# A change to a kernel

A Trainium2 kernel in raw Bass. Each change is traced through the code before it is run; then its result is given, and at the end why.

## The inputs

The reference program's inputs, by name, type and shape:

~~~text
x: float32 [8, 128, 512]
ctx_4096: float32 [8, 128, 512]
fside_Bx32xSxS2_0: float32 [8, 32, 128, 128]
mask_BxSxS2_bk0: bool [8, 128, 128]
L0_attn_up_w: float32 [128, 512]
L0_attn_gate_w: float32 [128, 512]
L0_attn_local_point: float32 [128]
L0_attn_local_approx_output: float32 [512, 128]
L0_attn_fuse_weight: float32 [512, 128, 6]
L0_attn_discount_factor: float32 [6]
L0_attn_ffn_gate_w: float32 [1248, 512]
L0_attn_ffn_up_w: float32 [1248, 512]
L0_attn_ffn_down_w: float32 [512, 1248]
L0_xattn_Wq: float32 [512, 4096]
L0_xattn_Wk: float32 [512, 4096]
L0_xattn_Wv: float32 [512, 4096]
L0_xattn_Wo: float32 [4096, 512]
L0_ffn_W_org: float32 [512, 512]
L0_ffn_lora_down: float32 [8, 512, 64]
L0_ffn_lora_up: float32 [8, 64, 512]
L0_ffn_lora_keys: float32 [8, 128]
L0_ffn_Wq: float32 [128, 512]
L1_attn_qkv_w: float32 [12288, 512]
L1_attn_out_w: float32 [512, 4096]
L1_attn_gate_w: float32 [4096, 512]
L1_attn_norm_w: float32 [4096]
L1_xattn_Wq: float32 [512, 512]
L1_xattn_Wk: float32 [512, 128]
L1_xattn_Wv: float32 [512, 128]
L1_xattn_Wo: float32 [512, 512]
L1_ffn_weight_q3: int8 [8192, 12]
L1_ffn_weight_norm: float32 [8192, 1]
L1_ffn_bias: float32 [512]
~~~

## The kernel

This version passes the check below. Parts that the changes do not touch are left out, as marked.

~~~python
import numpy as np
import concourse.bass as bass
from concourse import mybir
from contextlib import ExitStack
FP32 = mybir.dt.float32
F32R = mybir.dt.float32r
I32 = mybir.dt.int32
U8 = mybir.dt.uint8
ACT = mybir.ActivationFunctionType
ALU = mybir.AluOpType
AX = mybir.AxisListType
P = 128
# ... lines 13 to 21 left out
HG = 16
# ... lines 23 to 26 left out
PJ_PER = dict(ln=B, taylor=4, ffn=FG * 8, l0x=HG * 16, l0f=8, l1a=HG * 20, l1xv=4, l1x=4 * KC, l1f=4)
PJ_ORDER = ["ln0", "taylor", "ffn", "ln1", "l0x", "ln2", "l0f", "ln3", "l1a", "l1xv", "ln4", "l1x", "l1f", "ln5"]
OU_PER = dict(taylor=B, ffn=FG * B, l0x=HG * B, l0f=2 * B, l1a=HG * B, l1x=B, l1f=B)
OU_ORDER = ["taylor", "ffn", "l0x", "l0f", "l1a", "l1x", "l1f"]
CONSTS_IN = ["identity", "local_point", "discount", "bias", "lora_keys", "lora_wq", "expert_rows", "norm_w",
             "one", "block_mask", "q3", "q3_norm"]
FFN_STEPS = [("F", 0), ("F", 1), ("O", 0), ("F", 2), ("O", 1), ("F", 3), ("O", 2), ("O", 3)]
L0X_STEPS = [("T", 0), ("F", 0), ("V", 0), ("T", 1), ("F", 1), ("O", 0), ("V", 1), ("T", 2), ("F", 2), ("O", 1),
             ("V", 2), ("T", 3), ("F", 3), ("O", 2), ("V", 3), ("F", 4), ("S", 0), ("O", 3), ("F", 5), ("F", 6),
             ("F", 7)]
L1A_STEPS = [("F", 0), ("V", 0), ("F", 1), ("O", 0), ("V", 1), ("F", 2), ("O", 1), ("V", 2), ("F", 3), ("O", 2),
             ("V", 3), ("F", 4), ("O", 3), ("F", 5), ("S", 0), ("F", 6), ("F", 7), ("F", 8), ("F", 9)]
def halves(engine, groups, half, tail=True):
    last = groups - 1
    half((0, 0), None)
    with engine.Fori(0, last) as i:
        half((i, 1), (i, 0))
        half((i + 1, 0), (i, 1))
    half((last, 1), (last, 0))
    if tail:
        half(None, (last, 1))
def pairs(engine, pair):
    pair(0, True, False)
    with engine.Fori(1, B // 2 - 1) as i:
        pair(i, False, False)
    pair(B // 2 - 1, False, True)
def starts(order, per):
    at, out = 0, {}
    for name in order:
        out[name] = at
        at += per["ln" if name[:2] == "ln" else name]
    return out
PJ = starts(PJ_ORDER, PJ_PER)
HI = starts(PJ_ORDER, {k: v if k in ("ln", "l1x", "l1f") else 2 if k == "l1xv" else 0 for k, v in PJ_PER.items()})
OU = starts(OU_ORDER, OU_PER)
SC = dict(l0x=0, l1a=HG * B, l1x=2 * HG * B)
PV = dict(l0x=0, l1a=HG * B, l1x=2 * HG * B)
TP = dict(l0x=0, l1x=HG * B)
SLOT = dict(
    taylor=[0] * 5,
    ffn=[1, 1, 1],
    l0x=[1 + FG, 1 + FG, 1 + FG, 1],
    l0f=[1 + FG + HG, 1 + FG + HG, 1 + FG + HG, 1 + HG, 1],
    l0f_up=2 + FG + HG,
    l1a=[3 + FG + HG, 2 + FG + HG, 2 + FG + HG, 2 + HG, 2],
    l1x=[3 + FG + 2 * HG, 2 + FG + 2 * HG, 2 + FG + 2 * HG, 2 + 2 * HG, 2 + HG],
    l1x_o=[3 + FG + 2 * HG, 3 + FG + 2 * HG],
)
def build(nc, a):
    ctx = ExitStack()
    with ctx:
        def sb(name, shape, dt=FP32):
            return ctx.enter_context(nc.sbuf_tensor(name, shape, dt))
        def psum(name):
            return ctx.enter_context(nc.psum_tensor(name, [P, 512], FP32))
        def sem(name):
            return ctx.enter_context(nc.semaphore(name))
        RAW = sb("raw", [P, NSLOT, PIECE])
        WH = sb("w_hi", [P, NSLOT, PIECE], F32R)
        WL = sb("w_lo", [P, NSLOT, PIECE], F32R)
        X = sb("x", [P, B, D])
        XTH = sb("xt_hi", [P, KC, T], F32R)
        XTL = sb("xt_lo", [P, KC, T], F32R)
        CH = sb("ctx_hi", [P, KC, T], F32R)
        CL = sb("ctx_lo", [P, KC, T], F32R)
        NA = 3840
        with ExitStack() as shared:
            QK = shared.enter_context(nc.sbuf_tensor("queries_keys", [P, 4, 512], FP32))
            VT = shared.enter_context(nc.sbuf_tensor("values", [P, HB, 256], FP32))
            TA = shared.enter_context(nc.sbuf_tensor("probs_turned", [P, 2, 256], FP32))
        AH = sb("act_hi", [P, NA], F32R)
        with ExitStack() as shared:
            SQ = shared.enter_context(nc.sbuf_tensor("sumsq", [P, B, 256], FP32))
            G = shared.enter_context(nc.sbuf_tensor("gate", [P, 2, 512], FP32))
        AL = sb("act_lo", [P, NA], F32R)
        with ExitStack() as shared:
            FS = shared.enter_context(nc.sbuf_tensor("side", [P, 2, HB, 2, S], FP32))
        KXH = sb("keys_hi", [P, 2, 512], F32R)
        KXL = sb("keys_lo", [P, 2, 512], F32R)
        with ExitStack() as shared:
            M = shared.enter_context(nc.sbuf_tensor("mask_bias", [P, B, S], FP32))
            MI = shared.enter_context(nc.sbuf_tensor("mask_int", [P, B, S // 4], I32))
# ... lines 109 to 118 stand in the diff
        BIAS = sb("bias", [P, D])
        Q3 = sb("q3_packed", [P, 4, 16 * 3], I32)
        QN = sb("q3_norm", [P, 4, 16])
        QT = sb("q3_tmp", [P, 4, 64], I32)
        QU = sb("q3_tmp2", [P, 4, 64], I32)
        QN2 = sb("q3_norm2", [P, 64])
        ST = sb("bn_stats", [P, B, 6])
        MV = sb("bn_mean_var", [P, B, 2])
        VE = sb("var_eps", [P, B])
        SD = sb("std", [P, B])
        RS = sb("rstd", [P, B])
        LP = sb("local_point", [P, 1])
        DC = sb("discount", [P, 6])
        CE = sb("coef_exp", [P, 6])
        MX = sb("row_max", [P, 4, 4])
        NM = sb("neg_max", [P, 4, 4])
        SU = sb("row_sum", [P, 4, 2])
        SM = sb("row_sum_min", [P, 2])
        RC = sb("row_recip", [P, 4 * GQ])
        KEYS = sb("lora_keys", [P, E])
        LQ = sb("lora_wq", [P, KC, P])
        SEL = sb("expert_rows", [E, KC, P])
        XM = sb("x_sum", [P, KC, B])
        XM2 = sb("x_sum_lo", [P, KC, B])
        XM3 = sb("x_sum_all", [P, KC, B])
        LQT = sb("lora_q", [P, B])
        LS = sb("lora_exp", [B, E])
        LSM = sb("lora_stats", [B, 4])
        LCO = sb("lora_coef", [B, E])
        LCT = sb("lora_coef_t", [E, B])
        LCR = sb("lora_coef_rows", [P, KC, B])
        NW = sb("norm_w", [P, 2 * HG])
        ONE = sb("one", [P, 1])
        BM = sb("block_mask", [P, GQ])
        SS = sb("mean_sq", [P, B])
        SSD = sb("mean_sq_std", [P, B])
        YR = sb("y_scale", [P, B])
        pj = [psum("pj0"), psum("pj1")]
        sc = [psum("sc0"), psum("sc1")]
        tp = psum("tp")
        pv = psum("pv")
        ou = [psum("ou0"), psum("ou1")]
        consts_in, x_in, fs_in, mask_in = sem("consts_in"), sem("x_in"), [sem("fs_in0"), sem("fs_in1")], sem("mask_in")
        dt_in, out_done = sem("dt_in"), sem("out_done")
        w_in = [sem(f"w_in{s}") for s in range(NSLOT)]
        ta_used = sem("ta_used")
        w_hi = [sem(f"w_hi{s}") for s in range(NSLOT)]
        w_ready = [sem(f"w_ready{s}") for s in range(NSLOT)]
        dve_gate = sem("dve_gate")
        c_in, c_hi, c_ready = [sem("c_in0"), sem("c_in1")], sem("c_hi"), sem("c_ready")
        passed = sem("passed")
        ln_stat, ln_aggr, ln_var, ln_std, ln_rstd, ln_x = (sem(n) for n in
            ("ln_stat", "ln_aggr", "ln_var", "ln_std", "ln_rstd", "ln_x"))
        pj_full, pj_hi, pj_done = sem("pj_full"), sem("pj_hi"), sem("pj_done")
        ou_full, x_done = sem("ou_full"), sem("x_done")
        sc_full, sc_done = sem("sc_full"), sem("sc_done")
        tp_full, pt_hi, tp_done = sem("tp_full"), sem("pt_hi"), sem("tp_done")
        pv_full, ct_hi, pv_done = sem("pv_full"), sem("ct_hi"), sem("pv_done")
        ce_ready, ta_d, ta_k, ta_t, ta_hi, ta_lo = (sem(n) for n in
            ("ce_ready", "ta_d", "ta_k", "ta_t", "ta_hi", "ta_lo"))
        ff_sg, ff_hi, ff_lo = (sem(n) for n in ("ff_sg", "ff_hi", "ff_lo"))
        m_ready, fm_ready = sem("m_ready"), [sem("fm_ready0"), sem("fm_ready1")]
        sx_nm, sx_exp, sx_sm, sx_rc, sx_pn = (sem(n) for n in ("sx_nm", "sx_exp", "sx_sm", "sx_rc", "sx_pn"))
        lf_sum, lf_pe, lf_v, lf_a, lf_hi, lf_lo = (sem(n) for n in
            ("lf_sum", "lf_pe", "lf_v", "lf_a", "lf_hi", "lf_lo"))
        la_ssq = sem("la_ssq")
        y_zero, la_sg, la_gt, la_sqa, la_gfhi, la_gflo = (
            sem(n) for n in ("y_zero", "la_sg", "la_gt", "la_sqa", "la_gfhi", "la_gflo"))
        la_ss, la_v, la_a, la_y = sem("la_ss"), sem("la_v"), sem("la_a"), sem("la_y")
        pads_zero, pad_ready, on_done, lx_pn = (sem(n) for n in ("pads_zero", "pad_ready", "on_done", "lx_pn"))
        kr_full, kr_hi, kr_lo, kx_ready, lx_max, lx_nm, lx_exp, lx_rc, lx_on = (sem(n) for n in
            ("kr_full", "kr_hi", "kr_lo", "kx_ready", "lx_max", "lx_nm", "lx_exp", "lx_rc", "lx_on"))
        dq, w_deq, bias_added = sem("dq"), sem("w_deq"), sem("bias_added")
        def f32(ap):
            return ap.bitcast(FP32)
        def wslot(t, s, cols):
            return t[:, s, :].rearrange("p (c n) -> p c n", n=cols)
        def wpair(t, slots, c, cols):
            return wslot(t, slots[c // 2], cols)[:, c % 2, :]
        def heads_of(which, h, j):
# ... lines 199 to 219 left out
        def part(t, j):
# ... lines 221 to 229 left out
        block = ctx.enter_context(nc.Block())
        CONSTS = [IDN[:], LP[:], DC[:], BIAS[:], KEYS[:], LQ[:], SEL[:], NW[:], ONE[:], BM[:], Q3[:], QN[:]]
        @block.sync
        def _(sp):
            def load(s, k, src):
                if not isinstance(k, int) or k > 0:
# ... lines 236 to 248 left out
            sp.dma_start(MI[:], a["mask"]).then_inc(mask_in, 16)
# ... lines 250 to 260 left out
            with sp.Fori(0, HG) as i:
# ... lines 262 to 270 left out
            with sp.Fori(0, HG) as i:
# ... lines 272 to 277 left out
            for n, s in enumerate(WO_SLOTS):
# ... lines 279 to 284 left out
        def _(pool):
# ... lines 286 to 316 left out
            def add_masks(i):
                for hf in range(2):
                    pool.wait_ge(fs_in[hf], i * 16 + 16)
                    for h in range(2):
                        pool.tensor_tensor(FS[:, hf, :, h, :], FS[:, hf, :, h, :], M[:, hf * HB:(hf + 1) * HB, :],
                                           ALU.add).then_inc(fm_ready[hf], 1)
            for s, ahead in enumerate((6, 4, 0)):
# ... lines 324 to 326 left out
            with pool.Fori(1, HG) as i:
# ... lines 328 to 343 left out
            with pool.Fori(1, HG) as i:
                for s in (1, 2, 3, 0, 4):
                    split_lo(s, i + SLOT["l1a"][s])
            def both_heads(hf):
                at = slice(hf * HB, (hf + 1) * HB)
                pool.wait_ge(la_sqa, (HG - 1) * B + (hf + 1) * HB + 2)
                pool.tensor_tensor(SQ[:, at, 0:S], SQ[:, at, 0:S], SQ[:, at, S:2 * S], ALU.add).then_inc(la_ssq, 1)
# ... lines 351 to 357 left out
            for n, pads in enumerate(PADS):
# ... lines 359 to 366 left out
            def pair(i, first, last):
# ... lines 368 to 373 left out
                def block_keys(n, part):
                    t, kx = ((CH, KXH), (CL, KXL))[part]
                    if part == 0:
# ... lines 377 to 399 left out
        def _(pe):
# ... lines 401 to 405 left out
            def pj_free(n):
                if not isinstance(n, int) or n >= 2:
                    pe.wait_ge(pj_done, n - 1)
            def ou_free(n):
                if not isinstance(n, int) or n >= 2:
# ... lines 411 to 484 left out
            def l0x_half(now, before):
                for kind, n in L0X_STEPS:
                    if kind in "FS" and now:
                        i, hf = now
                    elif kind in "TVO" and before:
# ... lines 490 to 498 left out
                    elif kind == "F":
# ... lines 500 to 502 left out
                    elif kind == "S":
# ... lines 504 to 510 left out
                    elif kind == "T":
                        pe.wait_ge(sx_pn, t + 1)
                        pe.wait_ge(tp_done, t + 2)
                        for h in range(2):
                            last = pe.transpose(turned_probs(n)[:, h * S:(h + 1) * S],
                                                part(PR, n)[:, h * S:(h + 1) * S], IDN[:])
                        last.then_inc(tp_full, 1)
                    elif kind == "V":
# ... lines 519 to 536 left out
            halves(pe, HG, l0x_half)
# ... lines 538 to 580 left out
            def l1a_step(now, before, kind, n):
                if now if kind in "FS" else before:
# ... lines 583 to 592 left out
                    elif kind == "F":
# ... lines 594 to 596 left out
                    elif kind == "S":
# ... lines 598 to 604 left out
                    elif kind == "V":
# ... lines 606 to 609 left out
                        for h in range(2):
                            last = pe.matmul(pv[:, h * S:(h + 1) * S], VT[:, n, h * S:(h + 1) * S],
                                             part(PR, n)[:, h * S:(h + 1) * S], start=True, stop=True)
# ... lines 613 to 623 left out
            halves(pe, HG, l1a_half, tail=False)
# ... lines 625 to 640 left out
            def tail(kind, n):
                for k, m in L1A_STEPS:
                    if (k, m) == (kind, n):
                        l1a_step(None, (HG - 1, 1), kind, n)
# ... lines 645 to 671 left out
            pe.wait_ge(pv_done, PV["l1a"] + HG * B + 1)
# ... lines 673 to 682 left out
            def pair(i, first, last):
# ... lines 684 to 729 left out
                for m in range(16):
# ... lines 731 to 738 left out
                    if m == 12:
                        if first:
                            for n, s in enumerate(WO_SLOTS):
# ... lines 742 to 767 left out
        def _(act):
# ... lines 769 to 814 left out
            def l0x_half(now, before):
                for kind, n in L0X_STEPS:
                    if kind in "FS" and now:
                        i, hf = now
                    elif kind in "TVO" and before:
# ... lines 820 to 823 left out
                    def exps(j):
                        act.wait_ge(sx_nm, i * B + (hf * HB + j + 9))
                        for h in range(2):
                            p = part(PR, j)[:, h * S:(h + 1) * S]
# ... lines 828 to 841 left out
                    elif kind == "O":
# ... lines 843 to 845 left out
                    elif kind == "S":
                        exps(0)
                        exps(1)
                    elif kind == "T":
# ... lines 850 to 855 left out
            halves(act, HG, l0x_half)
# ... lines 857 to 872 left out
            def l1a_step(now, before, kind, n):
                if now if kind in "FS" else before:
# ... lines 875 to 883 left out
                    elif kind == "F":
                        m, bank = nth(PJ["l1a"], i, 20, hf * 10 + n)
                        act.wait_ge(pj_full, m + 1)
                        if n in (4, 5):
                            if not isinstance(i, int) or i or hf:
# ... lines 889 to 897 left out
                    elif kind == "V":
# ... lines 899 to 904 left out
            halves(act, HG, l1a_half, tail=False)
# ... lines 906 to 916 left out
            for n in range(HB):
                l1a_step(None, (HG - 1, 1), "V", n)
                l1a_step(None, (HG - 1, 1), "O", n)
# ... lines 920 to 935 left out
            for n, s in enumerate(WO_SLOTS):
# ... lines 937 to 952 left out
                    act.wait_ge(tp_full, n + 1)
                    act.wait_ge(pv_full, i * 16 + (PV["l1x"] + m - 1))
                    act.activation(AH[:, PT1 + bank * 512:PT1 + (bank + 1) * 512], tp[:], ACT.Copy).then_inc(pt_hi, 1)
                def heads(bb):
                    act.wait_ge(pv_full, i * 16 + (PV["l1x"] + 8 * bb + 8))
                    act.wait_ge(ou_full, i * 2 + (OU["l1x"] + bb))
                    act.activation(AH[:, ON1:ON1 + 512], (pv, ou[1])[bb % 2][:], ACT.Copy).then_inc(lx_on, 1)
                if first:
                    for c in range(KC):
                        queries(c)
                    exps(0)
                for m in range(16):
                    if not (last and m == 15):
                        exps(m + 1)
                    if m == 0 and not first:
                        queries(3)
                    if m in (10, 12, 14) and not last:
                        queries(KC + (m - 10) // 2)
                    if not (first and m == 0):
                        turned_hi(m - 1)
                    if m == 2 and not first:
                        heads(-1)
                    if m == 10:
                        heads(0)
                if last:
                    turned_hi(15)
                    heads(1)
            pairs(act, pair)
            for c in range(KC):
                fill = nth(PJ["l1f"], 0, 0, c)
                hi(fill, wpair(WH, L1F_SLOTS, c, 512), pj[fill[1]][:])
            layer_norm(5)
        @block.vector
        def _(dve):
            def lo(fill, hi_at, dst, src, hi_part, scale=None):
                dve.wait_ge(pj_hi, hi_at + 1)
                if scale is None:
                    dve.tensor_tensor(dst, src, f32(hi_part), ALU.subtract).then_inc(pj_done, 1)
                else:
                    dve.scalar_tensor_tensor(dst, src, scale, f32(hi_part), ALU.mult, ALU.subtract).then_inc(pj_done, 1)
            def add_output(n, bank, dst):
                dve.wait_ge(ou_full, n + 1)
                dve.tensor_tensor(dst, dst, ou[bank][:], ALU.add).then_inc(x_done, 1)
            def add_output_b(n, bank, b):
                add_output(n, bank, X[:, b, :])
            def add_last(n, bank, b):
                add_output(n, bank, X[:, b, :])
                dve.wait_ge(x_done, n + 1)
                dve.bn_stats(ST[:, b, :], X[:, b, :]).then_inc(ln_stat, 1)
            def layer_norm(l):
                if l:
                    dve.wait_ge(x_done, OU[{1: "l0x", 2: "l0f", 3: "l1a", 5: "l1f"}[l]])
                if l == 0:
                    for b in range(B):
                        dve.bn_stats(ST[:, b, :], X[:, b, :]).then_inc(ln_stat, 1)
                deviation(l)
                normed(l)
            def deviation(l):
                dve.wait_ge(ln_stat, B * (l + 1))
                for b in range(B):
                    last = dve.bn_aggr(MV[:, b, :], ST[:, b, :])
                last.then_inc(ln_aggr, 1)
                dve.wait_ge(ln_aggr, l + 1)
                dve.tensor_scalar(VE[:], MV[:, :, 1], EPS, None, ALU.add).then_inc(ln_var, 1)
            def normed(l, between=None):
                dve.wait_ge(ln_std, l + 1)
                dve.reciprocal(RS[:], SD[:]).then_inc(ln_rstd, 1)
                dve.wait_ge(ln_rstd, l + 1)
                def turned(b):
                    n, bank = nth(PJ[f"ln{l}"], 0, 0, b)
                    at = (slice(None), slice(None), slice(b * S, (b + 1) * S))
                    lo((n, bank), HI[f"ln{l}"] + b, XTL[at], pj[bank][:].rearrange("p (c s) -> p c s", c=KC), XTH[at])
                for b in range(B):
                    if b >= 2:
                        dve.wait_ge(pj_full, PJ[f"ln{l}"] + b - 1)
                    dve.tensor_scalar(PR[:, b % 2, :], X[:, b, :], MV[:, b, 0:1], RS[:, b:b + 1],
                                      ALU.subtract, ALU.mult).then_inc(ln_x, 1)
                    if b == 1 and between:
                        between()
                    if b >= 2:
# ... lines 1033 to 1066 stand in the diff
                dve.wait_ge(w_deq, 3 * part + 2)
                dve.tensor_tensor(wg, wg, norm[:, g].unsqueeze(2).broadcast_to((P, 16, 32)), ALU.subtract).then_inc(w_deq, 1)
            dve.sem_inc(sc_done, 2)
            dve.sem_inc(tp_done, 2)
            dve.sem_inc(pv_done, 1)
            dve.sem_inc(sx_nm, B)
            dve.sem_inc(la_sqa, 2)
            dve.sem_inc(on_done, 1)
            dve.wait_ge(x_in, 32)
            dve.wait_ge(ce_ready, 1)
            layer_norm(0)
            def taylor_outputs(hf):
                for b in range(HB):
                    dve.wait_ge(ou_full, OU["taylor"] + hf * HB + b + 1)
                    xb = X[:, hf * HB + b, :]
                    dve.tensor_tensor(xb, xb, taylor_banks[hf][b][:], ALU.add).then_inc(x_done, 1)
            for hf in range(2):
                up, delta, keep = TY[0], TY[1], TY[2]
                n0, bank0 = nth(PJ["taylor"], 0, 0, 2 * hf)
                dve.wait_ge(pj_full, n0 + 1)
                if hf:
                    dve.wait_ge(ta_lo, TAYLOR)
                dve.tensor_copy(up, pj[bank0][:]).then_inc(ta_t, 1)
                dve.wait_ge(pj_full, n0 + 2)
                dve.wait_ge(ta_t, hf * TAYLOR + 1)
                dve.tensor_scalar(delta, pj[1 - bank0][:], LP[:], None, ALU.subtract).then_inc(ta_d, 1)
                dve.wait_ge(ta_d, hf + 1)
                dve.tensor_scalar(keep, delta, -2.5, None, ALU.is_ge).then_inc(pj_done, 1)
                dve.wait_ge(pj_done, n0 + 1)
                dve.scalar_tensor_tensor(keep, delta, 2.5, keep, ALU.is_le, ALU.mult).then_inc(pj_done, 1)
                if hf:
                    taylor_outputs(0)
                for m in range(TAYLOR):
                    if m + 1 < TAYLOR:
                        src, dst = TY[3 * (m % 2)], TY[3 * ((m + 1) % 2)]
                        dve.wait_ge(ta_t, hf * TAYLOR + m + 1)
                        if hf * TAYLOR + m:
                            dve.wait_ge(ta_lo, hf * TAYLOR + m)
                        if m + 1 == 5:
                            dve.tensor_tensor(dst, src, delta, ALU.mult).then_inc(ta_k, 1)
                            dve.wait_ge(ta_k, hf + 1)
                            dve.tensor_tensor(dst, dst, keep, ALU.mult).then_inc(ta_t, 1)
                        else:
                            dve.tensor_tensor(dst, src, delta, ALU.mult).then_inc(ta_t, 1)
                    dve.wait_ge(ta_hi, hf * TAYLOR + m + 1)
                    if m:
                        dve.scalar_tensor_tensor(grp(AL, m), TY[3 * (m % 2)], CE[:, m - 1:m], f32(grp(AH, m)),
                                                 ALU.mult, ALU.subtract).then_inc(ta_lo, 1)
                    else:
                        dve.tensor_tensor(grp(AL, m), TY[0], f32(grp(AH, m)), ALU.subtract).then_inc(ta_lo, 1)
                if hf:
                    taylor_outputs(1)
            def ffn_half(now, before):
                def chunk_lo(i, hf, j):
                    dve.wait_ge(ff_hi, i * 4 + (2 * hf + j + 1))
                    g = 2 * hf + j
                    dve.tensor_tensor(grp(AL, g), HF[j], f32(grp(AH, g)), ALU.subtract).then_inc(ff_lo, 1)
                for kind, f in FFN_STEPS:
                    if kind == "F" and now:
                        i, hf = now
                        j = f // 2
                        n, bank = nth(PJ["ffn"], i, 8, hf * 4 + f)
                        if f % 2 == 0:
                            dve.wait_ge(ff_sg, i * 4 + (2 * hf + j + 1))
                            dve.wait_ge(pj_done, n)
                            dve.tensor_tensor(HF[j], pj[bank][:], SG, ALU.mult).then_inc(pj_done, 1)
                            if j:
                                chunk_lo(i, hf, 0)
                        else:
                            dve.wait_ge(pj_full, n + 1)
                            dve.wait_ge(pj_done, n)
                            dve.tensor_tensor(HF[j], HF[j], pj[bank][:], ALU.mult).then_inc(pj_done, 1)
                    if kind == "O" and before:
                        if now and f == 2:
                            chunk_lo(*now, 1)
                        i, hf = before
                        m, bank = nth(OU["ffn"], i, B, hf * HB + f)
                        (add_last if isinstance(i, int) and i == FG - 1 else add_output_b)(m, bank, hf * HB + f)
                if now and not before:
                    chunk_lo(*now, 1)
            halves(dve, FG, ffn_half)
            dve.wait_ge(mask_in, 16)
# ... lines 1149 to 1155 stand in the diff
                    dve.wait_ge(fm_ready[hf], i * 2 + 2)
                    dve.wait_ge(sc_full, i * B + (hf * HB + 2 * (j // 2) + 2))
                    dve.sem_inc(dve_gate, 1)
                    for h in range(2):
                        last = dve.tensor_tensor_reduce(
                            out=part(PR, j)[:, h * S:(h + 1) * S], in0=score(j)[:, h * S:(h + 1) * S],
                            in1=FS[:, hf, j, h, :], scale=1.0, scalar=-3e38, op0=ALU.add, op1=ALU.max,
                            accum_out=MX[:, j, h:h + 1])
                    last.then_inc(sc_done, 1)
                    dve.wait_ge(sc_done, t + 3)
                    dve.tensor_scalar(NM[:, j, 0:2], MX[:, j, 0:2], -1.0, MASKED / 10,
                                      ALU.mult, ALU.min).then_inc(sx_nm, 1)
                def normalise(i, hf, j):
                    t = i * B + (hf * HB + j)
                    dve.wait_ge(sx_exp, t + 1)
                    dve.tensor_scalar(SM[:], SU[:, j, :], 1e-30, None, ALU.max).then_inc(sx_sm, 1)
                    dve.wait_ge(sx_sm, t + 1)
                    dve.reciprocal(RC[:, 0:2], SM[:]).then_inc(sx_rc, 1)
                    dve.wait_ge(sx_rc, t + 1)
                    p = part(PR, j).rearrange("p (h s) -> p h s", h=2)
                    dve.tensor_tensor(p, p, RC[:, 0:2].unsqueeze(2).broadcast_to((P, 2, S)), ALU.mult).then_inc(sx_pn, 1)
                for kind, n in L0X_STEPS:
                    if kind in "FS" and now:
                        i, hf = now
                    elif kind in "TVO" and before:
                        i, hf = before
                        t = i * B + (hf * HB + n)
                    else:
                        continue
                    if kind == "F":
                        if n in (5, 6):
                            biased_max(i, hf, n - 3)
                    elif kind == "S":
                        biased_max(i, hf, 0)
                        biased_max(i, hf, 1)
                        normalise(i, hf, 0)
                    elif kind == "T":
                        if n + 1 < HB:
                            normalise(i, hf, n + 1)
                    elif kind == "V":
                        dve.wait_ge(ct_hi, t + 1)
                        dve.tensor_tensor(tile_b(AL), pv[:, 0:256], f32(tile_b(AH)), ALU.subtract).then_inc(pv_done, 1)
                    else:
                        m, bank = nth(OU["l0x"], i, B, hf * HB + n)
                        (add_last if isinstance(i, int) and i == HG - 1 else add_output_b)(m, bank, hf * HB + n)
            halves(dve, HG, l0x_half)
            dve.wait_ge(pj_done, PJ["ln2"])
            layer_norm(2)
            dve.wait_ge(pj_done, PJ["ln2"] + B)
            for dst, t in ((XM, XTH), (XM2, XTL)):
                dve.tensor_reduce(dst[:].rearrange("p c b -> p (c b)"),
                                  f32(t[:]).rearrange("p c (b s) -> p (c b) s", b=B), axis=AX.X, op=ALU.add).then_inc(lf_sum, 1)
            dve.wait_ge(lf_sum, 2)
            dve.tensor_tensor(XM3[:], XM[:], XM2[:], ALU.add).then_inc(lf_sum, 1)
            for b in range(B):
                n, bank = nth(OU["l0f"], 0, 0, b)
                add_output(n, bank, X[:, b, :])
            dve.wait_ge(lf_pe, 1)
            dve.tensor_scalar(LQT[:], sc[0][:, 0:B], 1.0 / S, None, ALU.mult).then_inc(lf_v, 1)
            dve.wait_ge(lf_pe, 2)
            dve.tensor_reduce(LSM[:, 0:1], sc[1][0:B, 0:E], axis=AX.X, op=ALU.max).then_inc(lf_v, 1)
            dve.wait_ge(lf_v, 2)
            dve.tensor_scalar(LSM[:, 1:2], LSM[:, 0:1], -P ** -0.5, None, ALU.mult).then_inc(lf_v, 1)
            dve.wait_ge(lf_a, 1)
            dve.reciprocal(LSM[:, 3:4], LSM[:, 2:3]).then_inc(lf_v, 1)
            dve.wait_ge(lf_v, 4)
            dve.tensor_scalar(LCO[:], LS[:], LSM[:, 3:4], None, ALU.mult).then_inc(lf_v, 1)
            dve.wait_ge(lf_pe, 3)
            dve.tensor_copy(LCT[:], sc[0][0:E, 0:B]).then_inc(lf_v, 1)
            dve.wait_ge(lf_pe, 4)
            dve.tensor_copy(LCR[:].rearrange("p c b -> p (c b)"), sc[1][:, 0:KC * B]).then_inc(lf_v, 1)
            dve.wait_ge(lf_v, 7)
            for hf in range(2):
                for e in range(KC):
                    n, bank = nth(PJ["l0f"], 0, 0, hf * 4 + e)
                    dve.wait_ge(pj_full, n + 1)
                    dve.tensor_tensor(TY[bank].rearrange("p (b s) -> p b s", b=HB),
                                      pj[bank][:].rearrange("p (b s) -> p b s", b=HB),
                                      LCR[:, e, hf * HB:(hf + 1) * HB].unsqueeze(2).broadcast_to((P, HB, S)),
                                      ALU.mult).then_inc(pj_done, 1)
                    dve.wait_ge(lf_hi, hf * 4 + e + 1)
                    dve.tensor_tensor(grp(AL, e), TY[bank], f32(grp(AH, e)), ALU.subtract).then_inc(lf_lo, 1)
                for b in range(HB):
                    n, bank = nth(OU["l0f"], 0, 0, B + hf * HB + b)
                    add_last(n, bank, hf * HB + b)
            layer_norm(3)
            def l1a_half(now, before):
                for kind, n in L1A_STEPS:
                    l1a_step(now, before, kind, n)
                if not before:
                    dve.wait_ge(y_zero, 2)
            def l1a_step(now, before, kind, n):
                def decayed(i, hf, j):
                    t = i * B + (hf * HB + j)
                    if hf == 0 and j == 0:
                        dve.wait_ge(dt_in, i * 16 + 16)
                    dve.wait_ge(sc_full, i * B + (SC["l1a"] + hf * HB + 2 * (j // 2) + 2))
                    dve.tensor_tensor(part(PR, j), score(j), DT[:], ALU.mult).then_inc(sc_done, 1)
                if now if kind in "FS" else before:
                    if kind in "FS":
                        i, hf = now
                    else:
                        i, hf = before
                        t = i * B + (hf * HB + n)
                    if kind == "F":
                        m, bank = nth(PJ["l1a"], i, 20, hf * 10 + n)
                        dve.wait_ge(la_sg, m + (1 - PJ["l1a"]))
                        if n in (4, 5):
                            g = G[:, n - 4, :]
                            dve.tensor_scalar(g, g, NW[:, bass.ds(i * 2 + (n - 4), 1)], None, ALU.mult).then_inc(pj_done, 1)
                        else:
                            x = n if n < 4 else n - 2
                            dst = QK[:, n, :] if n < 4 else VT[:, n - 6, :]
                            w = dst.shape[1]
# ... lines 1270 to 1275 stand in the diff
                    elif kind == "V":
                        bank, b = n % 2, hf * HB + n
                        dve.wait_ge(pv_full, t + (PV["l1a"] + 1))
                        dve.tensor_tensor(GT[bank].rearrange("p (h s) -> p h s", h=2),
                                          pv[:, 0:256].rearrange("p (h s) -> p h s", h=2),
                                          G[:, :, n * S:(n + 1) * S], ALU.mult).then_inc(la_gt, 1)
                        dve.wait_ge(la_gfhi, t + 1)
                        dve.tensor_tensor(tile_b(AL), GT[bank], f32(tile_b(AH)), ALU.subtract).then_inc(la_gflo, 1)
                        dve.wait_ge(pv_done, t + (PV["l1a"] + 2))
                        dve.tensor_tensor(SQ[:, b, :], SQ[:, b, :], SQT[bank], ALU.add).then_inc(la_sqa, 1)
                    else:
                        m, bank = nth(OU["l1a"], i, B, hf * HB + n)
                        add_output(m, bank, Y[:, hf * HB + n, :])
            halves(dve, HG, l1a_half, tail=False)
            def mean_square(hf):
                at = slice(hf * HB, (hf + 1) * HB)
                dve.wait_ge(la_ss, hf + 1)
                dve.tensor_scalar(SS[:, at], tp[:, at], 1.0 / (2 * HG * P), EPS, ALU.mult, ALU.add).then_inc(la_v, 1)
            def scaled(hf):
                at = slice(hf * HB, (hf + 1) * HB)
                dve.wait_ge(la_a, hf + 1)
                dve.reciprocal(YR[:, at], SSD[:, at]).then_inc(la_v, 1)
            def add_scaled(b):
                dve.wait_ge(la_v, 2 * (b // HB) + 2)
                dve.scalar_tensor_tensor(X[:, b, :], Y[:, b, :], YR[:, b:b + 1], X[:, b, :],
                                         ALU.mult, ALU.add).then_inc(la_y, 1)
            def stats(b):
                dve.wait_ge(la_y, b + 1)
                dve.bn_stats(ST[:, b, :], X[:, b, :]).then_inc(ln_stat, 1)
            for n in range(HB):
                l1a_step(None, (HG - 1, 1), "V", n)
                if n == 1:
                    mean_square(0)
                    scaled(0)
                if n >= 2:
                    for b in (2 * n - 4, 2 * n - 3):
                        add_scaled(b)
                l1a_step(None, (HG - 1, 1), "O", n)
            for b in range(HB):
                stats(b)
            mean_square(1)
            scaled(1)
            for b in range(HB, B):
                add_scaled(b)
            for b in range(HB, B):
                stats(b)
            deviation(4)
            def keys_lo(hf):
                at = slice(hf * HALF, (hf + 1) * HALF)
                for m, bank in enumerate(key_banks[hf]):
                    dve.wait_ge(kr_hi, hf * KC + m + 1)
                    dve.tensor_tensor(CL[:, m, at], bank[:], f32(CH[:, m, at]), ALU.subtract).then_inc(kr_lo, 1)
            for f in range(2):
                fill = nth(PJ["l1xv"], 0, 0, 2 + f)
                at = slice(V1 + f * HALF, V1 + (f + 1) * HALF)
                lo(fill, HI["l1xv"] + f, AL[:, at], pj[fill[1]][:], AH[:, at])
            normed(4, lambda: keys_lo(0))
            keys_lo(1)
            def pair(i, first, last):
                def queries(f):
                    fill = nth(PJ["l1x"], i, KC, f)
                    lo(fill, i * KC + (HI["l1x"] + f), q1(AL, f % KC), pj[fill[1]][:, 0:256], q1(AH, f % KC))
                def row_max(m):
                    n, bank = nth(SC["l1x"], i, 16, m)
                    dve.wait_ge(sc_full, n + 1)
                    dve.tensor_reduce(MX[:, bank, :], sc[bank][:].rearrange("p (h s) -> p h s", h=GQ),
                                      axis=AX.X, op=ALU.max).then_inc(lx_max, 1)
                    dve.wait_ge(lx_max, i * 16 + (m + 1))
                    dve.tensor_scalar(NM[:, bank, :], MX[:, bank, :], -HD ** -0.5, None, ALU.mult).then_inc(lx_nm, 1)
                def row_recip(m):
                    dve.wait_ge(lx_exp, i * 16 + (m + 3))
                    at = slice(m % 2 * GQ, (m % 2 + 1) * GQ)
                    dve.reciprocal(RC[:, m % 4 * GQ:(m % 4 + 1) * GQ], SUMS[:, at]).then_inc(lx_rc, 1)
                def turned_lo(m):
                    n, bank = nth(0, i, 16, m)
                    dve.wait_ge(pt_hi, n + 1)
                    at = slice(PT1 + bank * 512, PT1 + (bank + 1) * 512)
                    dve.tensor_tensor(AL[:, at], tp[:], f32(AH[:, at]), ALU.subtract).then_inc(tp_done, 1)
                def heads(bb):
                    dve.wait_ge(lx_on, i * 2 + (bb + 1))
                    at = slice(ON1, ON1 + 512)
                    dve.tensor_tensor(AL[:, at], (pv, ou[1])[bb % 2][:], f32(AH[:, at]), ALU.subtract).then_inc(on_done, 1)
                def add(bb):
# ... lines 1359 to 1367 left out
                for m in range(16):
# ... lines 1369 to 1387 left out
                    if m == 6 and not first:
                        add(-1)
                    if m == 14:
                        add(0)
                if last:
# ... lines 1393 to 1395 left out
                    add(1)
# ... lines 1397 to 1401 left out
            for b in range(B):
                dve.tensor_tensor(X[:, b, :], X[:, b, :], BIAS[:], ALU.add).then_inc(bias_added, 1)
# ... lines 1404 to 1411 left out
def kernel(**inputs):
# ... lines 1413 to 1419 left out
    for m, t in enumerate(terms):
# ... lines 1421 to 1437 left out
    qkv = g[L1 + "qkv_w"].reshape(2 * HG, 3, P, D).transpose(1, 0, 2, 3).reshape(3, 2 * HG * P, D)
# ... lines 1439 to 1447 left out
    side = g["fside_Bx32xSxS2_0"].reshape(2, HB, HG, 2, S, S).transpose(2, 0, 4, 1, 3, 5).reshape(HG, 2, P, 1024)
# ... lines 1449 to 1453 left out
    decay = decay.reshape(HG, 2, P, S).transpose(0, 2, 1, 3).reshape(HG, P, 256)
    experts = (np.arange(E * R)[None, :] // R == np.arange(E)[:, None]).astype(np.float32)
    arrays = dict(
        x=g["x"], ctx_t=g["ctx_4096"].reshape(T, KC, P).transpose(1, 2, 0), side=side,
        mask=g["mask_BxSxS2_bk0"].view(np.int32).transpose(1, 0, 2),
# ... lines 1459 to 1463 left out
        norm_w=g[L1 + "norm_w"].reshape(2 * HG, P).T, one=np.ones((P, 1), np.float32),
# ... lines 1465 to 1477 left out
~~~

## The check

Each version is built for the chip and then run in the instruction-level simulator with its race detector on. The run must end, and the outputs must be finite and agree with the reference within bounds. A version can fail by a data race, a semaphore race, a deadlock, NaN or inf, wrong values, a read of memory that it has not written, or a refusal by the build. The simulator fills memory that was never written with NaN and refuses most reads of bytes that still belong to an earlier tile. The race detector takes semaphore waits and drains, with what follows from them, as order. Queue order serves between TensorE's matmuls and transposes, except in the row-tile case below; on another engine it does not order a compute instruction's write after an earlier compute instruction's read, whatever the distance. It also counts as data races, when nothing orders them, two engines on one PSUM bank and 32-partition quadrant, reads included; two matmuls from different row tiles of one tiling mode into one bank and quadrant; and two Pool instructions in which different Q7 cores both read or both write the same 16 partitions, the cores being counted from each operand's start partition. A wait on an engine's compute instruction covers its earlier compute instructions. Most reads of SBUF or PSUM bytes last written under another tensor's name are refused, padding included.

## Change 1, to the kernel above

~~~diff
--- before.py
+++ after.py
@@ -109,10 +109,9 @@
         with ExitStack() as shared:
             Y = shared.enter_context(nc.sbuf_tensor("y", [P, B, D], FP32))
         VP = sb("values_padded", [P, 2, PIECE], F32R)
-        with ExitStack() as shared:
-            QI = shared.enter_context(nc.sbuf_tensor("q3_int", [P, 4, 64, 3], I32))
         W3 = sb("w3", [P, 2 * PIECE])
         W8 = sb("w3_bytes", [P, 2 * PIECE], U8)
+        QI = sb("q3_int", [P, 4, 64, 3], I32)
         PR = sb("probs", [P, 4, 512])
         DT = sb("decay", [P, 256])
         IDN = sb("identity", [P, P])
@@ -1033,34 +1032,36 @@
                         turned(b - 2)
                 turned(B - 2)
                 turned(B - 1)
-            def unpack():
-                steps = [0]
-                def step(ins):
-                    steps[0] += 1
-                    ins.then_inc(dq, 1)
-                    dve.wait_ge(dq, steps[0])
-                SHR, SHL, AND, OR = ALU.logical_shift_right, ALU.logical_shift_left, ALU.bitwise_and, ALU.bitwise_or
-                step(dve.tensor_copy(QI[:], Q3[:].bitcast(U8).rearrange("p o (n k) -> p o n k", k=3)))
+            SHR, SHL, AND, OR = ALU.logical_shift_right, ALU.logical_shift_left, ALU.bitwise_and, ALU.bitwise_or
+            FIELDS = [((0, 0, 7),), ((0, 3, 7),), ((0, 6, 3), (1, 1, 2)), ((1, 1, 7),), ((1, 4, 7),),
+                      ((1, 7, 1), (2, 3, 1)), ((2, 2, 7),), ((2, 5, 7),)]
+            FIELD_END = [1 + sum(2 if len(f) == 1 else 4 for f in FIELDS[:v]) for v in range(9)]
+            def widen():
+                dve.tensor_copy(QI[:], Q3[:].bitcast(U8).rearrange("p o (n k) -> p o n k", k=3)).then_inc(dq, 1)
+                norm = QN[:].rearrange("p o g -> p (o g)")
+                dve.tensor_tensor(QN2[:], norm, norm, ALU.add)
+            def unpack(v):
+                n, field = FIELD_END[v], FIELDS[v]
                 byte = [QI[:, :, :, k] for k in range(3)]
-                fields = [((0, 0, 7),), ((0, 3, 7),), ((0, 6, 3), (1, 1, 2)), ((1, 1, 7),), ((1, 4, 7),),
-                          ((1, 7, 1), (2, 3, 1)), ((2, 2, 7),), ((2, 5, 7),)]
-                w = W8[:, :].rearrange("p (n v) -> p n v", v=8)
-                for v, field in enumerate(fields):
-                    k, shift, mask = field[0]
-                    step(dve.tensor_scalar(QT[:], byte[k], shift, mask, SHR, AND))
-                    if len(field) > 1:
-                        k, mask, shift = field[1]
-                        step(dve.tensor_scalar(QU[:], byte[k], mask, shift, AND, SHL))
-                        step(dve.tensor_tensor(QT[:], QT[:], QU[:], OR))
-                    step(dve.tensor_copy(w[:, :, v], QT[:].rearrange("p o n -> p (o n)")))
-                norm = QN[:].rearrange("p o g -> p (o g)")
-                step(dve.tensor_tensor(QN2[:], norm, norm, ALU.add))
+                k, shift, mask = field[0]
+                dve.wait_ge(dq, n)
+                dve.tensor_scalar(QT[:], byte[k], shift, mask, SHR, AND).then_inc(dq, 1)
+                if len(field) > 1:
+                    k, mask, shift = field[1]
+                    dve.tensor_scalar(QU[:], byte[k], mask, shift, AND, SHL).then_inc(dq, 1)
+                    dve.wait_ge(dq, n + 2)
+                    dve.tensor_tensor(QT[:], QT[:], QU[:], OR).then_inc(dq, 1)
+                dve.wait_ge(dq, FIELD_END[v + 1] - 1)
+                dve.tensor_copy(W8[:, :].rearrange("p (n v) -> p n v", v=8)[:, :, v],
+                                QT[:].rearrange("p o n -> p (o n)")).then_inc(dq, 1)
             def dequantise(part):
                 n = part * 512
                 at = slice(n, n + 512)
                 g = slice(n // 32, n // 32 + 16)
                 norm = QN[:].rearrange("p o g -> p (o g)")
                 wg = W3[:, at].rearrange("p (g n) -> p g n", n=32)
+                if part == 0:
+                    dve.wait_ge(dq, FIELD_END[8])
                 dve.tensor_scalar(W3[:, at], W8[:, at], 1.0 / 7.0, None, ALU.mult).then_inc(w_deq, 1)
                 dve.wait_ge(w_deq, 3 * part + 1)
                 dve.tensor_tensor(wg, wg, QN2[:, g].unsqueeze(2).broadcast_to((P, 16, 32)), ALU.mult).then_inc(w_deq, 1)
@@ -1149,7 +1150,6 @@
             dve.tensor_scalar(MF, MI[:].bitcast(U8).rearrange("p b s -> p (b s)"), -1.0, MASKED,
                               ALU.add, ALU.mult).then_inc(m_ready, 1)
             layer_norm(1)
-            unpack()
             def l0x_half(now, before):
                 def biased_max(i, hf, j):
                     t = i * B + (hf * HB + j)
@@ -1270,6 +1270,11 @@
                             dve.tensor_tensor(dst, F[:, x % 2, 0:w], pj[bank][:, 0:w], ALU.mult).then_inc(pj_done, 1)
                         if n in (6, 7):
                             decayed(i, hf, n - 4)
+                        if isinstance(i, int) and i == HG - 1:
+                            if n == 0:
+                                widen()
+                            elif n < 9:
+                                unpack(n - 1)
                     elif kind == "S":
                         decayed(i, hf, 0)
                         decayed(i, hf, 1)
~~~

### Trace

1. The hunks in order.
 - Allocation: `QI` leaves the shared stack ahead of `W3` and becomes its own tensor after `W8`.
 - `unpack()` becomes `widen()` plus `unpack(v)`, using `FIELDS` and `FIELD_END`. Semaphore `dq`; tensors `QI`, `Q3`, `QN`, `QN2`, `QT`, `QU`, `W8`.
 - `dequantise(0)` gains a wait on `dq`.
 - The `unpack()` call after `layer_norm(1)` goes.
 - The F branch of the vector engine's `l1a_step` gains calls for group `HG - 1`.

2. Shapes behind the allocation. `wpair` puts two 512-column pieces in a slot, so `PIECE` is 1024. `G` is `[P, 2, 512]` and is cut as `n * S` for HB values of n, which gives HB = 4, S = 128, B = 8. D is 512, from `ou` and `X`. `Y` takes 8·512·4 = 16384 bytes. `VP` takes 8192, `W3` 8192, `W8` 2048. `QI` takes 4·64·3·4 = 3072.

3. Does `QI` collide with `Y` now that it lives during l1a? Before, `QI` started where `W3` starts, 8192 bytes into `Y`'s range, and was finished before l1a. Now `VP` and `W3` cover offsets 0 to 16384 exactly, the span of `Y`. `W8` lies at 16384 to 18432 and `QI` at 18432 to 21504. Both are beyond `Y`, and also beyond `M` and `MI`, which use 4096 + 1024 bytes from the same start. The new place is what keeps the late unpack off `Y`.

4. Does it still fit? `NSLOT` is not printed; the longest `SLOT` lists have five entries, so 5 is used.
 - Slots: 3·5·4096 = 61440. `X` 16384, giving 77824. Four `[P, KC, T]` tensors at 16384 each, giving 143360.
 - `AH` 15360 and `AL` 15360, giving 174080. `KXH` and `KXL` 8192, giving 182272.
 - `VP`, `W3`, `W8` 18432, giving 200704. `QI` 3072, giving 203776. `PR` 8192 and `DT` 1024, giving 212992.
 - The tensors from `IDN` to `YR` come to about 11.7 thousand bytes with small ones padded to 32. The larger ones are `BIAS`, `LQ` and `SEL` at 2048 each, `QT` and `QU` at 1024 each, and `Q3` at 768.
 
 The total is about 224670 against 229376 active bytes, leaving some 4700. The Trainium skill's page on SBUF gives about 208 KiB, 212992 bytes, once the descriptor scratch is taken. By this count the earlier version needs about 221600 and it builds, so either that scratch is not taken in full here or a left-out constant is smaller. Under the full active size the new version fits; the exact limit is not shown, so a small risk remains.

5. `FIELD_END`. Field lengths are 1, 1, 2, 1, 1, 2, 1, 1, costing 2, 2, 4, 2, 2, 4, 2, 2. The list is 1, 3, 5, 9, 11, 13, 17, 19, 21. The last entry, 21, equals one `widen` increment plus 20.

6. First trip, v = 0. `widen` copies to `QI`, and dq becomes 1. `dve.wait_ge(dq, n)` with n = 1 orders the `QI` read after it. `QT` is written, dq 2. `dve.wait_ge(dq, FIELD_END[v + 1] - 1)` waits for 2; the copy into `W8` brings 3. At v = 1 the wait for 3 means the copy's read of `QT` is over before `QT` is rewritten.

7. Middle trip, v = 2, n = 5. `QT` brings 6 and `QU` brings 7. These write different tensors and both only read `QI`. The wait for n + 2 = 7 precedes the OR, which brings 8. The wait for 9 − 1 = 8 precedes the copy, which brings 9. At v = 5 the wait for 13 covers the earlier OR's read of `QU`. Its steps reach 17 in the same way.

8. Last trip, v = 7, n = 19: `QT` 20, wait 20, copy 21. `dequantise(0)` waits for 21, so every one of the eight columns of `W8` is written first. Later parts come after it on the same queue.

9. `QN2` has lost its increment: is its write ordered before `dequantise` reads it? It is issued between `widen`'s copy and the first `QT` op. That op raises dq to 2, and a wait on an engine's compute instruction covers its earlier compute instructions. The wait for 21 therefore covers `QN2`; the reading op also follows the wait on `w_deq`. No semaphore is needed on the line itself.

10. Are all the calls issued, and once? `halves` runs (0, 0) with an int. Then `Fori(0, 15)` issues (i, 1) and (i + 1, 0) with a loop value, and finally `half((last, 1), (last, 0))` runs with the int 15. Group 15 half 0 comes from the loop with a non-int i, so `isinstance(i, int) and i == HG - 1` holds only for (15, 1). `L1A_STEPS` has F 0 to 9: n = 0 calls `widen`, n = 1 to 8 call `unpack(0)` to `unpack(7)` in ascending order, n = 9 calls nothing. The later tail calls use kinds V and O with `now` None and cannot enter the branch. Exactly 21 increments result.

11. Neighbours on the queue. The new instructions touch none of `F`, `QK`, `VT`, `G`, `PR` or PSUM, and their waits are on the vector engine's own earlier increments. No other engine has to act for them, so no cycle can form. `Q3` and `QN` come from constant loads; the vector engine read them earlier in the passing program, so whatever ordered that still stands ahead of this later point.

12. Does the removed block take a needed wait away? Its waits were on dq alone, guarding `QI`, `QT`, `QU`, `QN2` and `W8`. `W3` no longer shares bytes with `QI`, so that write-after-read hazard is gone. `W3` over `Y` existed before, with the reads in `add_scaled` and the la_y waits in `stats` unchanged. The calls of `dequantise` are in left-out lines, unchanged by the diff. No printed line other than these uses dq.

13. Operands. The shifts, masks, the u8 copy and the strided `W8` output are the same operations on SBUF as before, on the vector engine. `QI` is fully written under its own name before any read, and so is `W8`.

14. Weighing. No data or semaphore fault appears. The riskiest access is `dequantise(0)` reading `W8` and `QN2`, closed by `dve.wait_ge(dq, FIELD_END[8])` with 21 increments issued. The remaining doubt is 3072 bytes more of SBUF with a margin that cannot be fixed exactly. The forecast is a pass.

Verdict before the run: it passes the check (chance of passing: 87 in 100).

### Result

The version passed the check.

## Why change 1 passed

A near version read memory that it had not written, or went out of bounds:

~~~text
RuntimeError: Attempt to read data for sbuf tensor y (id: 26) accessed memory that's potentially conflicting with
  - q3_int (line 79, 
~~~

From that version to this one:

~~~diff
--- before.py
+++ after.py
@@ -110,7 +110,7 @@
             Y = shared.enter_context(nc.sbuf_tensor("y", [P, B, D], FP32))
         VP = sb("values_padded", [P, 2, PIECE], F32R)
-        QI = sb("q3_int", [P, 4, 64, 3], I32)
         W3 = sb("w3", [P, 2 * PIECE])
         W8 = sb("w3_bytes", [P, 2 * PIECE], U8)
+        QI = sb("q3_int", [P, 4, 64, 3], I32)
         PR = sb("probs", [P, 4, 512])
         DT = sb("decay", [P, 256])
~~~

The riskiest point is where `QI` lives once `widen()` runs inside the last l1a half. `Y` is being accumulated then by `add_output(m, bank, Y[:, hf * HB + n, :])`. `Y` takes 16384 bytes per partition, and its range is handed out again to the tensors allocated after it. `VP` (8192) and `W3` (8192) fill exactly that range, so `W8` starts at 16384 and `QI` at 18432, clear of `Y`.

The near version put `QI` between `VP` and `W3`, at 8192 to 11264: all of `Y[:, 4, :]` and half of `Y[:, 5, :]`. `widen()` then overwrote sums from the earlier groups, and a later read of `y` was refused with `q3_int` named. The first such read is likely the tail's `add_output` for batch 4; the message does not name the instruction. Only the place of `QI` differs between the two.

The deciding rule, that most reads of bytes last written under another tensor's name are refused, comes from the check and the message. The start kernel also placed `QI` over `Y`, but unpacked right after `layer_norm(1)`, before the l1a sums. The counts also close: `FIELD_END[8]` is 21, and the guarded calls make 21 `dq` increments.

On a chip. No chip run of this version is shown, and a pass in the simulator leaves that open.

The trace in hindsight. Step 3 decided it: it put `QI` at "18432 to 21504", beyond the 16384 bytes of `Y`, and named that as what keeps the late unpack off `Y`. Step 10 added that the branch fires only for half (15, 1), and step 5 that the list ends at 21; both recount.



Step 4 rested on a guessed five slots and an unknown reserve. The pass settles that the extra 3072 bytes fit the build, but not the slot count or the exact limit. Step 12 left the calls of `dequantise` to left-out lines.

To carry over. When work on a scratch tensor is moved later in a kernel with overlaid allocations, add up the byte offsets and check which tensors sharing its range are live at the new time. The order of the allocation lines alone can decide it.
